# A change to a kernel

A Trainium2 kernel in raw Bass. Each change is traced through the code before it is run; then its result is given, and at the end why.

## The inputs

The reference program's inputs, by name, type and shape:

~~~text
L0_attn_hidden_states: float32 [8, 1024, 256]
L0_attn_cos: float32 [256, 16]
L0_attn_sin: float32 [256, 16]
L0_attn_wq: float32 [256, 256]
L0_attn_bq: float32 [256]
L0_attn_wk: float32 [256, 256]
L0_attn_wv: float32 [256, 256]
L0_attn_bv: float32 [256]
L0_attn_wo: float32 [256, 256]
L0_attn_bo: float32 [256]
L0_ffn_gate_w: float32 [16, 256]
L0_ffn_Wg: float32 [16, 512, 256]
L0_ffn_Wu: float32 [16, 512, 256]
L0_ffn_Wd: float32 [16, 256, 512]
L0_ffn_Ws_g: float32 [512, 256]
L0_ffn_Ws_u: float32 [512, 256]
L0_ffn_Ws_d: float32 [256, 512]
~~~

## The kernel

This version passes the check below. Parts that the changes do not touch are left out, as marked.

~~~python
import concourse.bass as bass
from concourse import mybir
from contextlib import ExitStack
F32 = mybir.dt.float32
BF16 = mybir.dt.bfloat16
FR = mybir.dt.float32r
I32 = mybir.dt.int32
U32 = mybir.dt.uint32
ALU = mybir.AluOpType
ACT = mybir.ActivationFunctionType
AX = mybir.AxisListType
P = 128
QUAD = 32
EPS = 1e-5
NEWTON_STEPS = 3
RSQRT_MAGIC = float(0x5F3759DF)
D, F, E = 256, 512, 16
class Tally:
    def __init__(self, sem, base=0):
        self.sem, self.base, self.n = sem, base, 0
    def inc(self, instruction):
        instruction.then_inc(self.sem, 1)
        self.n += 1
    def wait(self, engine):
        engine.wait_ge(self.sem, self.base + self.n)
# ... lines 26 to 38 left out
RSQRT_STEPS = 3 + 3 * NEWTON_STEPS
def three(nc, out, hi, lo, stationary, moving, first, last):
    a_hi, a_lo = hi[0][stationary], lo[0][stationary]
    b_hi, b_lo = hi[1][moving], lo[1][moving]
    nc.tensor.matmul(out, a_hi, b_hi, start=first, stop=False)
    nc.tensor.matmul(out, a_hi, b_lo, start=False, stop=False)
    return nc.tensor.matmul(out, a_lo, b_hi, start=False, stop=last)
def attention(nc, d, ident, SC, B):
    H, NH, HD = 256, 16, 16
    T = 1024
    TT = T // P
    G = NH // 4
    KH = H // P
    STEPS = G * 2 * TT
    UNITS = 2 * G
    LEAD, LAG = 12, 2
    ROPE_TILES = 2
    ROT = 4
    RING = 3
    P_STEPS = 3
    LAST = B * STEPS
    CHECKS = 32 * UNITS * B
    TILES = (6, 7, 0, 1, 2, 3, 4, 5)
    BESIDE = {0: (-1, "aot", 0, 0), 1: (-1, "aot", 1, 0), 2: (0, "qT", 2, 0), 3: (0, "v", 7), 4: (0, "qT", 2, 1),
              5: (-1, "proj", 0), 6: (0, "q2", 1), 7: (-1, "aot", 0, 1), 8: (-1, "aot", 1, 1), 9: (-1, "proj", 1),
              10: (-1, "proj", 2), 11: (-1, "proj", 3), 12: (-1, "proj", 4), 13: (-1, "proj", 5), 14: (0, "q2", 2),
              15: (0, "qT", 3, 0), 16: (-1, "proj", 6), 17: (0, "qT", 3, 1), 18: (-1, "proj", 7), 19: (1, "xt", 0, 0),
              20: (1, "xt", 1, 0), 21: (1, "xt", 0, 1), 22: (0, "q2", 3), 23: (1, "xt", 1, 1), 24: (1, "q", 6), 25: (1, "k", 6),
              26: (1, "q", 7), 27: (1, "k", 7), 28: (1, "q", 0), 29: (1, "k", 0), 30: (0, "q2", 4), 31: (1, "q", 1),
              32: (1, "k", 1), 33: (1, "q", 2), 34: (1, "k", 2), 35: (1, "q", 3), 36: (1, "k", 3), 37: (-1, "x2t", 0, 0),
              38: (0, "q2", 5), 39: (-1, "x2t", 1, 0), 40: (1, "q", 4), 41: (-1, "x2t", 0, 1), 42: (-1, "x2t", 1, 1),
              43: (1, "k", 4), 44: (1, "q", 5), 45: (1, "k", 5), 46: (0, "q2", 6), 47: (-1, "lg", 0), 48: (-1, "lg", 1),
              49: (1, "qT", 0, 0), 50: (1, "qT", 0, 1), 51: (1, "v", 0), 52: (1, "v", 1), 53: (1, "v", 2), 54: (0, "q2", 7),
              55: (1, "v", 3), 56: (1, "qT", 1, 0), 57: (1, "qT", 1, 1), 58: (1, "v", 4), 59: (1, "v", 5), 60: (1, "v", 6),
              62: (1, "q2", 0)}
    FIRST = {61: (1, "v", 0), 52: (1, "v", 1), 53: (1, "v", 2), 55: (1, "v", 3), 56: (1, "qT", 1, 0), 57: (1, "qT", 1, 1),
             58: (1, "v", 4), 59: (1, "v", 5), 60: (1, "v", 6), 62: (1, "q2", 0)}
    def beside(V):
        b, S = V // STEPS, V % STEPS
        out = []
        if V >= 11 and S % 8 == 3:
            unit = (V - 11) // 8
            out.append(("ot", unit // UNITS, unit % UNITS))
        table = BESIDE if V >= 0 else FIRST
        if S in table:
            more, kind, *rest = table[S]
            if 0 <= b + more < B:
                out.append((kind, b + more, *rest))
        return out
    HEAD = ([("xt", 0, h, half) for half in range(2) for h in range(KH)]
            + [(n, 0, i) for i in TILES for n in ("q", "k")]
            + [("qT", 0, 0, 0), ("qT", 0, 0, 1), ("bo",)])
    TAIL = ([("ot", B - 1, UNITS - 1)] + [("aot", B - 1, h, half) for half in range(2) for h in range(KH)]
            + [("proj", B - 1, i) for i in range(TT)] + [("x2t", B - 1, h, half) for half in range(2) for h in range(KH)]
            + [("lg", B - 1, half) for half in range(2)])
    ORDER = HEAD + [item for V in range(-LEAD, LAST)
                    for item in ([("ex", V, j) for j in range(4)] if V >= 0 else []) + beside(V)] + TAIL
    PLACE = {item: n for n, item in enumerate(ORDER)}
    assert len(PLACE) == len(ORDER)
    def done(item):
        return PLACE[item] + 1
    def check(m):
        unit, n = m // 32, m % 32
        return unit, (2, 3, 0, 1)[n % 4], n // 4 % 2, 4 * (unit % 2) + n // 8
    ctx = ExitStack()
    with ctx:
        def sb(name, shape, dt):
            return ctx.enter_context(nc.sbuf_tensor("sb_" + name, shape, dt))
        def sem(name):
            return ctx.enter_context(nc.semaphore(name))
        identb = sb("identb", [P, P], BF16)
        WH = sb("WH", [P, KH, 4 * H], FR)
        WL = sb("WL", [P, KH, 4 * H], FR)
# ... lines 112 to 115 left out
        b_q = sb("b_q", [P, H], F32)
        QS = [sb(f"QS{n}", [P, H], F32) for n in range(2)]
        cs_in = sb("cs_in", [P, 2, ROPE_TILES, HD], F32)
        cosb = sb("cosb", [P, ROPE_TILES, HD], BF16)
        sinb = sb("sinb", [P, ROPE_TILES, HD], BF16)
        XA = sb("XA", [P, TT, H], F32)
        XR = sb("XR", [P, TT, H], F32)
        XN2 = sb("XN2", [P, TT, H], F32)
        XH = sb("XH", [P, KH, T], FR)
        XL = sb("XL", [P, KH, T], FR)
        XT = sb("XT", [P, KH, T], F32)
        AH = sb("AH", [P, KH, T], FR)
        AL = sb("AL", [P, KH, T], FR)
        QP = [sb(f"QP{n}", [P, TT, NH, QUAD], BF16) for n in range(2)]
        KP = sb("KP", [P, TT, NH, QUAD], BF16)
        QT = [sb(f"QT{g}", [P, T], BF16) for g in range(G)]
        KT = [sb(f"KT{g}", [P, T], BF16) for g in range(G)]
        VA = [sb(f"VA{n}", [P, TT, NH, QUAD], F32) for n in range(2)]
        PR = [sb(f"PR{n}", [P, 4, 512], F32) for n in range(P_STEPS)]
        OT = sb("OT", [P, 512], F32)
        AR = sb("AR", [P, 16, HD + 1], F32)
        AO = sb("AO", [P, TT, H], F32)
        W_raw = AO[:].rearrange("p a c -> p (a c)").rearrange("p (k n) -> p k n", k=KH)
        PJ = [sb(f"PJ{n}", [P, H], F32) for n in range(4)]
        LG = sb("LG", [P, TT, E], F32)
        MX = sb("MX", [P, 2, 2, 4, 4], F32)
        rest = sb("rest", [P, 4, 4], F32)
        RD = sb("RD", [P, 16], F32)
# ... lines 144 to 149 left out
        powers = sb("powers", [P, TT, E], F32)
        top = sb("top", [P, TT], F32)
        total = sb("total", [P, TT], F32)
        rt1 = sb("rt1", [P, ROPE_TILES, NH, HD], BF16)
        rt2 = sb("rt2", [P, ROPE_TILES, NH, HD], BF16)
        act_scratch = sb("act_scratch", [P, 1], F32)
        ring = [ctx.enter_context(nc.psum_tensor(f"ring{i}", [P, 512], F32)) for i in range(RING)]
        rot = [ctx.enter_context(nc.psum_tensor(f"rot{i}", [P, 512], F32)) for i in range(ROT)]
        pv_bank = ctx.enter_context(nc.psum_tensor("pv", [P, 512], F32))
# ... lines 159 to 177 left out
        rope_done = sem("rope_done")
        ring_full = sem("ring_full")
        ring_done = sem("ring_done")
        rot_full = sem("rot_full")
        rot_done = sem("rot_done")
        maxima_ready = sem("maxima_ready")
        parts_ready = sem("parts_ready")
        pv_done = sem("pv_done")
        ot_ready = sem("ot_ready")
        recip_ready = sem("recip_ready")
        ao_ready = sem("ao_ready")
        q_biased = sem("q_biased")
# ... lines 190 to 193 left out
        N_CONST = 7
        block = ctx.enter_context(nc.Block())
        @block.sync
        def _(sp):
            def rows(name, b):
                return d[name][bass.ds(b * T, T), :].rearrange("(i p) h -> p i h", p=P)
            sp.dma_start(XA[:], rows("x", 0)).then_inc(xa_in, 16)
            sp.dma_start(ident[:], d["ident"]).then_inc(ident_in, 16)
            for n, name in enumerate(("wq", "wk", "wv", "wo")):
                sp.dma_start(W_raw[:, :, H * n:H * n + H], d[name].rearrange("(k p) n -> p k n", p=P)).then_inc(w_in, 16)
            sp.dma_start(b_q[:], d["bq"].partition_broadcast(P)).then_inc(const_in, 16)
            for k in range(KH):
                sp.dma_start(bv_in[:, k:k + 1], d["bv"][P * k:P * k + P].rearrange("(p o) -> p o", o=1)).then_inc(const_in, 16)
            sp.dma_start(b_o[:], d["bo"].partition_broadcast(P)).then_inc(const_in, 16)
            sp.dma_start(cs_in[:, 0], d["cos"].rearrange("(i p) h -> p i h", p=P)).then_inc(const_in, 16)
            sp.dma_start(cs_in[:, 1], d["sin"].rearrange("(i p) h -> p i h", p=P)).then_inc(const_in, 16)
            sp.dma_start(gw[:], d["gwT"].rearrange("(k p) e -> p k e", p=P)).then_inc(const_in, 16)
            def load_next(b):
                sp.wait_ge(rot_done, done(("xt", b - 1, 1, 1)))
                sp.dma_start(XA[:], rows("x", b)).then_inc(xa_in, 16)
            def store_x1(b):
                sp.wait_ge(x1_ready, TT * (b + 1))
                sp.dma_start(rows("out", b), XR[:]).then_inc(x1_out, 16)
            def store_xn2(b):
                for h in range(2):
                    sp.wait_ge(xn2_ready[h], 2 * (b + 1))
                sp.dma_start(rows("xn2", b), XN2[:]).then_inc(xn2_out, 16)
            sp.dma_start(XR[:], rows("x", 0)).then_inc(xr_in, 16)
            load_next(1)
            for b in range(B):
                if b:
                    store_x1(b - 1)
                if b + 2 < B:
                    load_next(b + 2)
                if b:
                    store_xn2(b - 1)
                    sp.wait_ge(x1_out, 16 * b)
                    sp.wait_ge(xn2_out, 16 * b)
                    sp.dma_start(XR[:], rows("x", b)).then_inc(xr_in, 16)
            store_x1(B - 1)
            store_xn2(B - 1)
            sp.wait_ge(x1_out, 16 * B)
            sp.wait_ge(xn2_out, 16 * B)
        @block.gpsimd
        def _(pool):
            own = Tally(pool_own)
            for n in range(2):
                own.inc(nc.gpsimd.memset(VA[n][:], 0.0))
                own.wait(pool)
                nc.gpsimd.memset(VA[n][:, :, :, HD:HD + 1], 1.0).then_inc(fills, 1)
            def rope(b):
                pool.wait_ge(rot_done, done(("k", b, 7)))
                pool.wait_ge(q_biased, TT * b + 2)
                for n, A in enumerate((QP[b % 2], KP)):
                    if n:
                        pool.wait_ge(rope_done, 2 * b + 1)
                    a = A[:, TT - ROPE_TILES:TT, :, 0:HD]
                    h = HD // 2
                    def over(c, lo, hi):
                        return c[:, :, lo:hi].unsqueeze(2).to_broadcast([P, ROPE_TILES, NH, hi - lo])
                    nc.gpsimd.tensor_tensor(rt1[:], a, over(cosb, 0, HD), ALU.mult)
                    nc.gpsimd.tensor_tensor(rt2[:, :, :, 0:h], a[:, :, :, h:HD], over(sinb, 0, h), ALU.mult)
                    own.inc(nc.gpsimd.tensor_tensor(rt2[:, :, :, h:HD], a[:, :, :, 0:h], over(sinb, h, HD), ALU.mult))
                    own.wait(pool)
                    nc.gpsimd.tensor_tensor(a, rt1[:], rt2[:], ALU.add).then_inc(rope_done, 1)
            def clear_maxima(b):
                own.inc(nc.gpsimd.memset(QP[b % 2][:, :, :, HD:HD + 3], 0.0))
                own.wait(pool)
            def split_maxima(unit):
                b, g, qh = unit // UNITS, unit % UNITS // 2, unit % 2
                to = [QP[b % 2][:, 4 * qh:4 * qh + 4, 4 * g:4 * g + 4, HD + n].rearrange("p t j -> p j t") for n in range(3)]
                whole = MX[:, unit % 2, 0]
                pool.wait_ge(maxima_ready, unit + 1)
                own.inc(nc.gpsimd.tensor_copy(to[0], whole))
                own.wait(pool)
                own.inc(nc.gpsimd.tensor_tensor(rest[:], whole, to[0], ALU.subtract))
                own.wait(pool)
                own.inc(nc.gpsimd.tensor_copy(to[1], rest[:]))
                own.wait(pool)
                own.inc(nc.gpsimd.tensor_tensor(rest[:], rest[:], to[1], ALU.subtract))
                own.wait(pool)
                nc.gpsimd.tensor_copy(to[2], rest[:]).then_inc(parts_ready, 1)
            def split(item, hi, lo, ready):
                _, b, h, half = item
                c = slice(512 * half, 512 * half + 512)
                pool.wait_ge(rot_done, done(item))
                own.inc(nc.gpsimd.tensor_copy(hi[:, h, c], XT[:, h, c]))
                own.wait(pool)
                nc.gpsimd.tensor_tensor(lo[:, h, c], XT[:, h, c], hi[:, h, c].bitcast(F32), ALU.subtract).then_inc(ready, 1)
            def bias_q(b, i):
                pool.wait_ge(rot_done, done(("q", b, i)))
                n = TILES.index(i)
                out = QP[b % 2][:, i, :, 0:HD]
                nc.gpsimd.tensor_tensor(out, QS[n % 2][:].rearrange("p (h c) -> p h c", c=HD),
                                        b_q[:].rearrange("p (h c) -> p h c", c=HD), ALU.add).then_inc(q_biased, 1)
            def add_projection(b, i):
                pool.wait_ge(rot_done, done(("proj", b, i)))
                pool.wait_ge(bias_ready, TT // 2 * (b + 1))
                nc.gpsimd.tensor_tensor(XR[:, i, :], XR[:, i, :], PJ[i % 4][:], ALU.add).then_inc(x1_ready, 1)
            def add_bias(b, n):
                pool.wait_ge(xr_in, 16 * (b + 1))
                x = XR[:, 2 * n:2 * n + 2, :]
                nc.gpsimd.tensor_tensor(x, x, b_o[:].unsqueeze(1).to_broadcast([P, 2, H]), ALU.add).then_inc(bias_ready, 1)
            def normalise(n, b, out, src, ready, quarter):
                pool.wait_ge(rstd_ready[n], b)
                i = slice(2 * quarter, 2 * quarter + 2)
                shape = [P, 2, H]
                own.inc(nc.gpsimd.tensor_tensor(out[:, i, :], src[:, i, :], mv[n][:, i, 0:1].to_broadcast(shape),
                                                ALU.subtract))
                own.wait(pool)
                nc.gpsimd.tensor_tensor(out[:, i, :], out[:, i, :], rstd[n][:, i].unsqueeze(2).to_broadcast(shape),
                                        ALU.mult).then_inc(ready[quarter // 2], 1)
            def scale(unit):
                b, g, qh = unit // UNITS, unit % UNITS // 2, unit % 2
                pool.wait_ge(recip_ready, unit + 1)
                nc.gpsimd.tensor_tensor(
                    AO[:, 4 * qh:4 * qh + 4, 64 * g:64 * g + 64].rearrange("p t (j c) -> p t j c", c=HD),
                    AR[:, :, 0:HD].rearrange("p (t j) c -> p t j c", j=4),
                    RD[:].rearrange("p (t j) -> p t j", j=4).unsqueeze(3).to_broadcast([P, 4, 4, HD]),
                    ALU.mult).then_inc(ao_ready, 1)
            pool.wait_ge(ident_in, 16)
            pool.wait_ge(const_in, 16 * N_CONST)
            pool.wait_ge(const_ready, 1)
            for i in TILES:
                bias_q(0, i)
                if i == TILES[1]:
                    rope(0)
            pool.wait_ge(rot_done, done(("bo",)))
            nc.gpsimd.tensor_tensor(b_o[:], b_o[:], PJ[0][:], ALU.add).then_inc(bo_ready, 1)
            pool.wait_ge(bo_ready, 1)
            for n in range(TT // 2):
# ... lines 325 to 354 left out
        def _(dve):
            own = Tally(dve_own)
            for A in (*QP, KP):
                own.inc(nc.vector.memset(A[:], 0.0))
            own.wait(dve)
            own.inc(nc.vector.memset(KP[:, :, :, HD:HD + 3], -1.0))
            def gather_stats(src, tiles):
                for i in tiles:
                    own.inc(nc.vector.bn_stats(stats[:, i, :], src[:, i, :]))
            def merge_stats(n, tiles):
                own.wait(dve)
                for i in tiles:
                    own.inc(nc.vector.bn_aggr(mv[n][:, i, :], stats[:, i, :]))
            def newton(n, k):
                own.wait(dve)
                step = rsqrt_step(nc, k, rstd[n][:], nt1[:], nt2[:], mv[n][:, :, 1])
                if k == RSQRT_STEPS - 1:
                    step.then_inc(rstd_ready[n], 1)
                else:
                    own.inc(step)
            def normalise(n, b, out, src, ready):
                dve.wait_ge(rstd_ready[n], b)
                for i in range(TT):
                    step = nc.vector.tensor_scalar(out[:, i, :], src[:, i, :], mv[n][:, i, 0:1], rstd[n][:, i:i + 1],
                                                   ALU.subtract, ALU.mult)
                    if i % 2:
                        step.then_inc(ready[i // (TT // 2)], 1)
            def split(item, hi, lo, ready):
                _, b, h, half = item
                c = slice(512 * half, 512 * half + 512)
                dve.wait_ge(rot_done, done(item))
                own.inc(nc.vector.tensor_copy(hi[:, h, c], XT[:, h, c]))
                own.wait(dve)
                nc.vector.tensor_tensor(lo[:, h, c], XT[:, h, c], hi[:, h, c].bitcast(F32), ALU.subtract).then_inc(ready, 1)
            def maximum(m):
                unit, j, half, qt = check(m)
                dve.wait_ge(ring_full, m + 1)
                nc.vector.reduce_max(MX[:, unit % 2, half, j, qt % 4:qt % 4 + 1], ring[m % RING][:], AX.X
                                     ).then_inc(ring_done, 1)
            def join_halves(unit):
                dve.wait_ge(ring_done, 32 * (unit + 1))
                nc.vector.tensor_tensor(MX[:, unit % 2, 0], MX[:, unit % 2, 0], MX[:, unit % 2, 1],
                                        ALU.max).then_inc(maxima_ready, 1)
            def weighted(unit):
                dve.wait_ge(rot_done, done(("ot", unit // UNITS, unit % UNITS)))
                nc.vector.reciprocal(RD[:], AR[:, :, HD]).then_inc(recip_ready, 1)
            def shift_logits(b):
                dve.wait_ge(rot_done, done(("lg", b, 1)))
                own.inc(nc.vector.reduce_max(top[:], LG[:], AX.X))
                own.wait(dve)
                nc.vector.tensor_tensor(shifted[:], LG[:], top[:].unsqueeze(2).to_broadcast([P, TT, E]),
                                        ALU.subtract).then_inc(shifted_ready, 1)
            def finish_gates(b):
                dve.wait_ge(powers_ready, b + 1)
                own.inc(nc.vector.reduce_sum(total[:], powers[:], AX.X))
                own.wait(dve)
                own.inc(nc.vector.reciprocal(total[:], total[:]))
                own.wait(dve)
                own.inc(nc.vector.tensor_tensor(SC[:, :, b * E:b * E + E], powers[:],
                                                total[:].unsqueeze(2).to_broadcast([P, TT, E]), ALU.mult))
# ... lines 415 to 496 left out
        def _(act):
            act.wait_ge(w_in, 64)
            nc.scalar.copy(WH[:], W_raw[:]).then_inc(wh_ready, 1)
            def empty(item):
                n = PLACE[item]
                R = rot[n % ROT]
                kind = item[0]
                act.wait_ge(rot_full, n + 1)
                if kind == "ex":
                    _, V, j = item
                    if j == 0 and V >= P_STEPS:
                        act.wait_ge(pv_done, V - P_STEPS + 1)
                    out = nc.scalar.activation(PR[V % P_STEPS][:, j, :], R[:], ACT.Exp, scale=0.25)
                elif kind in ("xt", "aot", "x2t"):
                    _, b, h, half = item
                    if kind == "xt" and b >= 2:
                        act.wait_ge(as_ready, 4 * (b - 1))
                    if kind == "x2t" and b + 2 < B:
                        act.wait_ge(xs_ready, 4 * (b + 3))
                    elif kind == "x2t":
                        act.wait_ge(as_ready, 4 * (b + 1))
                    out = nc.scalar.copy(XT[:, h, 512 * half:512 * half + 512], R[:])
                elif kind == "q":
                    _, b, i = item
                    n = TT * b + TILES.index(i)
                    if n >= 2:
                        act.wait_ge(q_biased, n - 1)
                    out = nc.scalar.copy(QS[n % 2][:], R[:, 0:H])
                elif kind == "k":
                    _, b, i = item
                    out = nc.scalar.copy(KP[:, i, :, 0:HD], R[:, 0:H].rearrange("p (h c) -> p h c", c=HD))
                elif kind == "qT":
                    _, b, g, n = item
                    out = nc.scalar.copy((QT, KT)[n][g][:], R[:].bitcast(BF16))
                elif kind == "v":
                    _, b, i = item
                    if i == 0:
                        act.wait_ge(fills, 2)
                    out = nc.scalar.copy(VA[b % 2][:, i, :, 0:HD], R[:, 0:H].rearrange("p (h c) -> p h c", c=HD))
                elif kind == "q2":
# ... lines 537 to 539 left out
                elif kind == "ot":
                    unit = UNITS * item[1] + item[2]
                    if unit:
                        act.wait_ge(ao_ready, unit)
                    out = nc.scalar.copy(AR[:], R[:].rearrange("p (a c) -> p a c", c=QUAD)[:, :, 0:HD + 1])
                elif kind == "bo":
                    out = nc.scalar.copy(PJ[0][:], R[:, 0:H])
                elif kind == "proj":
                    _, b, i = item
                    if TT * b + i >= 4:
                        act.wait_ge(x1_ready, TT * b + i - 3)
                    elif i == 0:
                        act.wait_ge(bo_ready, 1)
                    out = nc.scalar.copy(PJ[i % 4][:], R[:, 0:H])
                elif kind == "lg":
                    _, b, half = item
                    if b:
                        act.wait_ge(shifted_ready, b)
                    out = nc.scalar.copy(LG[:, 4 * half:4 * half + 4, :], R[:, 0:4 * E].rearrange("p (t e) -> p t e", e=E))
                out.then_inc(rot_done, 1)
            def evacuate(unit):
                act.wait_ge(pv_done, 8 * (unit + 1))
                nc.scalar.copy(OT[:], pv_bank[:]).then_inc(ot_ready, 1)
            def gate_powers(b):
                act.wait_ge(shifted_ready, b + 1)
                nc.scalar.activation(powers[:], shifted[:], ACT.Exp).then_inc(powers_ready, 1)
            act.wait_ge(ident_in, 16)
# ... lines 567 to 584 left out
        def _(pe):
            pe.wait_ge(ident_in, 16)
            def bank(item):
                n = PLACE[item]
                if n >= ROT:
                    pe.wait_ge(rot_done, n - ROT + 1)
                return rot[n % ROT]
            def turned(R, src, h, half):
                for m in range(4):
                    out = nc.tensor.transpose(R[:, P * m:P * m + P], src[:, 4 * half + m, P * h:P * h + P], ident[:])
                return out
            def fill(item):
                R = bank(item)
# ... lines 598 to 602 left out
                elif kind == "aot":
                    _, b, h, half = item
                    pe.wait_ge(ao_ready, UNITS * b + UNITS - 1 + half)
                    out = turned(R, AO, h, half)
                elif kind == "x2t":
# ... lines 608 to 620 left out
                    for k in range(KH):
                        out = nc.tensor.matmul(R[:, 0:H], bv[:, k, :], W_raw[:, k, 3 * H:4 * H], start=(k == 0),
                                               stop=(k == KH - 1))
                elif kind == "qT":
                    _, b, g, n = item
                    A = (QP[b % 2], KP)[n]
                    pe.wait_ge(rope_done, 2 * (b + 1))
                    pe.wait_ge(q_biased, TT * (b + 1))
                    pe.wait_ge(rot_done, done(("k", b, 5)))
                    for m in range(TT):
                        out = nc.tensor.transpose(R[:].bitcast(BF16)[:, P * m:P * m + P],
                                                  A[:, m, 4 * g:4 * g + 4, :].rearrange("p h c -> p (h c)"), identb[:])
                elif kind == "q2":
                    _, b, n = item
                    g, qh = n // 2, n % 2
                    pe.wait_ge(parts_ready, UNITS * b + n + 1)
                    for m in range(4):
                        out = nc.tensor.transpose(R[:].bitcast(BF16)[:, P * m:P * m + P],
                                                  QP[b % 2][:, 4 * qh + m, 4 * g:4 * g + 4, :].rearrange("p h c -> p (h c)"),
                                                  identb[:])
                elif kind == "ot":
                    pe.wait_ge(ot_ready, UNITS * item[1] + item[2] + 1)
                    for m in range(4):
                        out = nc.tensor.transpose(R[:, P * m:P * m + P], OT[:, P * m:P * m + P], ident[:])
# ... lines 645 to 650 left out
                elif kind == "lg":
                    _, b, half = item
                    pe.wait_ge(rot_done, done(("x2t", b, 1, half)))
                    for m in range(4):
                        i = 4 * half + m
                        for h in range(KH):
                            out = nc.tensor.matmul(R[:, E * m:E * m + E], XT[:, h, P * i:P * i + P], gw[:, h, :],
                                                   start=(h == 0), stop=(h == KH - 1))
                out.then_inc(rot_full, 1)
            def head(j):
                return slice(QUAD * j, QUAD * j + QUAD)
            def score_rows(m):
                unit, j, half, qt = check(m)
                b, g = unit // UNITS, unit % UNITS // 2
                if m % 64 == 0:
                    pe.wait_ge(rot_done, done(("qT", b, g, 1)))
                if m >= RING:
                    pe.wait_ge(ring_done, m - RING + 1)
                r = head(j)
                nc.tensor.matmul(ring[m % RING][:], QT[g][r, P * qt:P * qt + P], KT[g][r, 512 * half:512 * half + 512],
                                 start=True, stop=True, tile_position=(r.start, 0)).then_inc(ring_full, 1)
            def score_turned(V, j):
                unit = V // 8
                b, g, qh, kt = unit // UNITS, unit % UNITS // 2, unit % 2, V % 8
                if kt == 0 and j == 0:
                    pe.wait_ge(rot_done, done(("q2", b, unit % UNITS)))
                R = bank(("ex", V, j))
                r = head(j)
                nc.tensor.matmul(R[:], KT[g][r, P * kt:P * kt + P], QT[g][r, 512 * qh:512 * qh + 512], start=True, stop=True,
                                 tile_position=(r.start, 0)).then_inc(rot_full, 1)
            def weigh_values(V):
                unit, kt = V // 8, V % 8
                b, g = unit // UNITS, unit % UNITS // 2
                if kt == 0 and unit:
                    pe.wait_ge(ot_ready, unit)
                pe.wait_ge(rot_done, done(("ex", V, 3)))
                for j in range(4):
                    out = nc.tensor.matmul(pv_bank[head(j), :], VA[b % 2][:, kt, 4 * g + j, :], PR[V % P_STEPS][:, j, :],
                                           start=(kt == 0), stop=(kt == TT - 1))
                out.then_inc(pv_done, 1)
# ... lines 691 to 714 left out
KD, KF = D // P, F // P
CAP = 128
def feed_forward(nc, d, ident, SC, WT, IX, W, WH, WL, shared_out, B, shared):
    T = 1024
    TT = T // P
    BE = B * E
    CT = 4 if shared else B // 2
    N = CT * P
    HALVES = 2
    K = HALVES if shared else 2 * HALVES
    R = B if shared else E // 2
    ROUNDS = CAP // 8
    SHARED_STORES = 16 * B * HALVES // 2
    tag = "sh_" if shared else "ex_"
    ctx = ExitStack()
    with ctx:
        def sb(name, shape, dt):
            return ctx.enter_context(nc.sbuf_tensor(tag + name, shape, dt))
        def sem(name):
            return ctx.enter_context(nc.semaphore(tag + name))
        XG = [sb(f"XG{c}", [P, CT, D], F32) for c in range(2)]
        XH = [sb(f"XH{c}", [P, KD, N], FR) for c in range(2)]
        XL = [sb(f"XL{c}", [P, KD, N], FR) for c in range(2)]
        GL = [sb(f"GL{c}", [P, N], F32) for c in range(2)]
        HF = [sb(f"HF{c}", [P, N], F32) for c in range(2)]
        HH = [sb(f"HH{c}", [P, KF, N], FR) for c in range(2)]
        HL = [sb(f"HL{c}", [P, KF, N], FR) for c in range(2)]
        YS = [sb(f"YS{c}", [P, CT, D], F32) for c in range(2)]
# ... lines 743 to 752 left out
        else:
            rows_in = sb("rows_in", [P, B], U32)
            rows_out = sb("rows_out", [P, B], U32)
            WC = [sb(f"WC{q}", [P, B], F32) for q in range(2)]
            pool_scratch = sb("pool_scratch", [P, 1], F32)
        gu = [ctx.enter_context(nc.psum_tensor(f"{tag}gu{i}", [P, 2, 512], F32)) for i in range(2)]
        turned = ctx.enter_context(nc.psum_tensor(f"{tag}turned", [P, KD, 512], F32))
        y = ctx.enter_context(nc.psum_tensor(f"{tag}y", [P, 2, 512], F32))
# ... lines 761 to 785 left out
        own_sem = sem("own")
        block = ctx.enter_context(nc.Block())
        def groups(engine, body):
            body(0, True, R == 1)
            if R > 2:
                with engine.Fori(1, R - 1) as r:
                    body(r, False, False)
            if R > 1:
                body(R - 1, False, True)
        Y_INC = CT if not shared else 1
        X_INC = 16 if shared else 16 * CT
        def expert(r, k):
            return 2 * r + k // HALVES
        def weights_at(e):
            if e is None:
                return [d["SgT"], d["SuT"], d["SdT"]]
            return [d["WgT"][bass.ds(e * D, D), :], d["WuT"][bass.ds(e * D, D), :], d["WdT"][bass.ds(e * F, F), :]]
        def load_weights(sp, e):
            for i, src in enumerate(weights_at(e)):
                sp.dma_start(W[i][:], src.rearrange("(k p) n -> p k n", p=P)).then_inc(w_in[i], 16)
        def turn_of(e):
            if shared:
                return 0 if e is None else 1
            return e - 1
# ... lines 810 to 812 left out
                def rows(name, n):
                    return d[name][bass.ds(n * N, N), :].rearrange("(i p) h -> p i h", p=P)
                def load(r, k):
                    n = r * K + k
                    if not (isinstance(n, int) and n < 2):
                        sp.wait_ge(turned_full, n - 1)
                    sp.dma_start(XG[k % 2][:], rows("xn2", n)).then_inc(x_in[k % 2], 16)
                def load_x1(r, k):
                    n = r * K + k
                    if not (isinstance(n, int) and n < 2):
                        sp.wait_ge(ys_ready, n - 1)
                    sp.dma_start(X1[k % 2][:], rows("out", n)).then_inc(x1_in[k % 2], 16)
                def store(r, k):
                    n = r * K + k
                    sp.wait_ge(ys_ready, n + 1)
                    sp.dma_start(rows("out", n), YS[k % 2][:]).then_inc(y_out[k % 2], 16)
# ... lines 829 to 835 left out
                def group(r, first, last):
                    for k in range(K):
                        if not (last and k >= K - 2):
                            load(r if k < K - 2 else r + 1, (k + 2) % K)
                        if not (first and k == 0):
                            store(r if k else r - 1, (k - 1) % K)
                        if not (last and k == K - 1):
                            load_x1(r if k < K - 1 else r + 1, (k + 1) % K)
# ... lines 844 to 847 left out
                def load_next(e):
                    if not (isinstance(e, int) and e == 0):
                        sp.wait_ge(wl_ready, 3 * (turn_of(e) + 1))
                    load_weights(sp, e + 1)
# ... lines 852 to 858 left out
        def _(pool):
            if shared:
                return
            def settle(own):
                if not isinstance(own.base, int) or own.base + own.n > 0:
                    own.wait(pool)
                own.inc(nc.gpsimd.tensor_tensor(pool_scratch[:], ident[:, 0:1], ident[:, 0:1], ALU.mult))
            def take_rows(IC, e, own, taken):
                settle(own)
                nc.gpsimd.tensor_copy(IC[:], IX[:, :, bass.ds(e, 1)].rearrange("p b a -> p (b a)")
                                      ).then_inc(taken, 1)
                pool.wait_ge(taken, e + 1)
# ... lines 871 to 908 left out
            HEAD = own.n
            PER = 2 * K + 2 * (K // HALVES)
            def group(r, first, last):
                own = Tally(settled, HEAD if first else HEAD + r * PER - 1)
                for k in range(K):
                    if not (last and k >= K - 2):
                        gather(r if k < K - 2 else r + 1, (k + 2) % K, own)
                    if not (first and k == 0):
                        scatter(r if k else r - 1, (k - 1) % K, own)
# ... lines 918 to 924 left out
            def split_weights(e, q, i):
                act.wait_ge(w_in[i], 16 * (turn_of(e) + 1))
                nc.scalar.copy(WH[q][i][:], W[i][:]).then_inc(wh_ready, 1)
            def split_tokens(r, k):
                n = r * K + k
                act.wait_ge(turned_full, n + 1)
                nc.scalar.copy(XH[k % 2][:], turned[:, :, 0:N]).then_inc(xh_ready, 1)
            def gelu(n, f):
                act.wait_ge(gu_full, KF * n + f + 1)
                nc.scalar.activation(GL[f % 2][:], gu[f % 2][:, 0, 0:N], ACT.Gelu).then_inc(gelu_ready, 1)
            def high(n, k, f):
                act.wait_ge(hf_ready, KF * n + f + 1)
                nc.scalar.copy(HH[k % 2][:, f, :], HF[f % 2][:]).then_inc(hh_ready, 1)
# ... lines 938 to 972 left out
        def _(dve):
            def split_weights(e, q, i):
                dve.wait_ge(wh_ready, 3 * turn_of(e) + i + 1)
                nc.vector.tensor_tensor(WL[q][i][:], W[i][:], WH[q][i][:].bitcast(F32),
                                        ALU.subtract).then_inc(wl_ready, 1)
            def take_scores(e, q):
                if not (isinstance(e, int) and e < 2):
                    dve.wait_ge(ys_ready, Y_INC * HALVES * (e - 1))
                nc.vector.tensor_copy(WC[q][:], WT[:, :, bass.ds(e, 1)].rearrange("p b a -> p (b a)")
                                      ).then_inc(wc_ready, 1)
            def split_tokens(r, k):
                n = r * K + k
                dve.wait_ge(xh_ready, n + 1)
                nc.vector.tensor_tensor(XL[k % 2][:], turned[:, :, 0:N], XH[k % 2][:].bitcast(F32),
                                        ALU.subtract).then_inc(xl_ready, 1)
            def product(n, f):
                i = KF * n + f
                if not (isinstance(i, int) and i < 2):
                    dve.wait_ge(hl_ready, i - 1)
                dve.wait_ge(gelu_ready, i + 1)
                nc.vector.tensor_tensor(HF[f % 2][:], GL[f % 2][:], gu[f % 2][:, 1, 0:N], ALU.mult).then_inc(hf_ready, 1)
            def low(n, k, f):
                dve.wait_ge(hh_ready, KF * n + f + 1)
                nc.vector.tensor_tensor(HL[k % 2][:, f, :], HF[f % 2][:], HH[k % 2][:, f, :].bitcast(F32),
                                        ALU.subtract).then_inc(hl_ready, 1)
# ... lines 998 to 1015 left out
            CHUNKS = R * K
            TURNS = -(-ROUNDS // CHUNKS)
            def select(s, part, own):
                own.wait(dve)
                if part == 0:
                    nc.vector.memset(dve_scratch[:], 0.0)
                    own.inc(nc.vector.max(v8[:], sct[:]))
                elif part == 1:
                    nc.vector.tensor_copy(vals[:, bass.ds(8 * s, 8)], v8[:])
                    own.inc(nc.vector.max_index(i8[:], v8[:], sct[:]))
                else:
                    nc.vector.tensor_copy(inds[:, bass.ds(8 * s, 8)], i8[:])
                    own.inc(nc.vector.match_replace(sct[:], v8[:], sct[:], -1.0))
# ... lines 1029 to 1091 left out
            def turn_tokens(r, k):
                n = r * K + k
                pe.wait_ge(x_in[k % 2], X_INC * (r * (K // 2) + k // 2 + 1))
                if not (isinstance(n, int) and n == 0):
                    pe.wait_ge(xl_ready, n)
                for c in range(KD):
                    for t in range(CT):
                        out = nc.tensor.transpose(turned[:, c, P * t:P * t + P], XG[k % 2][:, t, P * c:P * c + P], ident[:])
                out.then_inc(turned_full, 1)
            def up(n, k, q, f):
                i = KF * n + f
                if not (isinstance(i, int) and i < 2):
                    pe.wait_ge(hf_ready, i - 1)
                for m in range(2):
                    for c in range(KD):
                        out = three(nc, gu[f % 2][:, m, 0:N], (WH[q][m], XH[k % 2]), (WL[q][m], XL[k % 2]),
                                    (slice(None), c, slice(P * f, P * f + P)), (slice(None), c, slice(None)),
                                    c == 0, c == KD - 1)
                out.then_inc(gu_full, 1)
            def weight_set(k):
                return 1 if shared else k // HALVES % 2
            def need_weights(r, k, i):
                if shared and isinstance(r, int) and r == 0 and k == 0:
                    pe.wait_ge(wl_ready, i)
                if not shared and not (isinstance(r, int) and expert(r, k) == 0):
                    pe.wait_ge(wl_ready, 3 * turn_of(expert(r, k)) + i)
# ... lines 1118 to 1158 left out
def program(nc, d, B):
    with ExitStack() as ctx:
        SC = ctx.enter_context(nc.sbuf_tensor("gate_scores", [P, 1024 // P, B * E], F32))
        WT = ctx.enter_context(nc.sbuf_tensor("taken_scores", [P, B, E], F32))
        IX = ctx.enter_context(nc.sbuf_tensor("taken_rows", [P, B, E], U32))
        ident = ctx.enter_context(nc.sbuf_tensor("identity", [P, P], F32))
        attention(nc, d, ident, SC, B)
        shapes = [[P, KD, F], [P, KD, F], [P, KF, D]]
        W = [ctx.enter_context(nc.sbuf_tensor(f"weights{i}", shape, F32)) for i, shape in enumerate(shapes)]
        WH, WL = [[[ctx.enter_context(nc.sbuf_tensor(f"weights_{part}{q}{i}", shape, FR)) for i, shape in enumerate(shapes)]
                   for q in range(2)] for part in ("high", "low")]
        shared_out = [ctx.enter_context(nc.semaphore(f"shared_out{c}")) for c in range(2)]
        feed_forward(nc, d, ident, SC, WT, IX, W, WH, WL, shared_out, B, True)
        feed_forward(nc, d, ident, SC, WT, IX, W, WH, WL, shared_out, B, False)
def kernel(**inputs):
# ... lines 1174 to 1177 left out
    B, T, H = a["hidden_states"].shape
# ... lines 1179 to 1190 left out
    d = {n: nc.dram_tensor(n, v.shape, mybir.dt.from_np(v.dtype), kind="ExternalInput").ap() for n, v in arrays.items()}
    d["xn2"] = nc.dram_tensor("xn2", (B * T, H), F32, kind="Internal").ap()
    d["out"] = nc.dram_tensor("out", (B * T, H), F32, kind="ExternalOutput").ap()
# ... lines 1194 to 1197 left out
~~~

## The check

Each version is built for the chip and then run in the instruction-level simulator with its race detector on. The run must end, and the outputs must be finite and agree with the reference within bounds. A version can fail by a data race, a semaphore race, a deadlock, NaN or inf, wrong values, a read of memory that it has not written, or a refusal by the build. The simulator fills memory that was never written with NaN and refuses most reads of bytes that still belong to an earlier tile.

## Change 1, to the kernel above

~~~diff
--- before.py
+++ after.py
@@ -59,19 +59,19 @@
     LAST = B * STEPS
     CHECKS = 32 * UNITS * B
     TILES = (6, 7, 0, 1, 2, 3, 4, 5)
-    BESIDE = {0: (-1, "aot", 0, 0), 1: (-1, "aot", 1, 0), 2: (0, "qT", 2, 0), 3: (0, "v", 7), 4: (0, "qT", 2, 1),
+    BESIDE = {0: (-1, "aot", 0, 0), 1: (-1, "aot", 1, 0), 3: (0, "v", 7),
               5: (-1, "proj", 0), 6: (0, "q2", 1), 7: (-1, "aot", 0, 1), 8: (-1, "aot", 1, 1), 9: (-1, "proj", 1),
               10: (-1, "proj", 2), 11: (-1, "proj", 3), 12: (-1, "proj", 4), 13: (-1, "proj", 5), 14: (0, "q2", 2),
-              15: (0, "qT", 3, 0), 16: (-1, "proj", 6), 17: (0, "qT", 3, 1), 18: (-1, "proj", 7), 19: (1, "xt", 0, 0),
+              16: (-1, "proj", 6), 18: (-1, "proj", 7), 19: (1, "xt", 0, 0),
               20: (1, "xt", 1, 0), 21: (1, "xt", 0, 1), 22: (0, "q2", 3), 23: (1, "xt", 1, 1), 24: (1, "q", 6), 25: (1, "k", 6),
               26: (1, "q", 7), 27: (1, "k", 7), 28: (1, "q", 0), 29: (1, "k", 0), 30: (0, "q2", 4), 31: (1, "q", 1),
               32: (1, "k", 1), 33: (1, "q", 2), 34: (1, "k", 2), 35: (1, "q", 3), 36: (1, "k", 3), 37: (-1, "x2t", 0, 0),
               38: (0, "q2", 5), 39: (-1, "x2t", 1, 0), 40: (1, "q", 4), 41: (-1, "x2t", 0, 1), 42: (-1, "x2t", 1, 1),
               43: (1, "k", 4), 44: (1, "q", 5), 45: (1, "k", 5), 46: (0, "q2", 6), 47: (-1, "lg", 0), 48: (-1, "lg", 1),
-              49: (1, "qT", 0, 0), 50: (1, "qT", 0, 1), 51: (1, "v", 0), 52: (1, "v", 1), 53: (1, "v", 2), 54: (0, "q2", 7),
-              55: (1, "v", 3), 56: (1, "qT", 1, 0), 57: (1, "qT", 1, 1), 58: (1, "v", 4), 59: (1, "v", 5), 60: (1, "v", 6),
+              51: (1, "v", 0), 52: (1, "v", 1), 53: (1, "v", 2), 54: (0, "q2", 7),
+              55: (1, "v", 3), 58: (1, "v", 4), 59: (1, "v", 5), 60: (1, "v", 6),
               62: (1, "q2", 0)}
-    FIRST = {61: (1, "v", 0), 52: (1, "v", 1), 53: (1, "v", 2), 55: (1, "v", 3), 56: (1, "qT", 1, 0), 57: (1, "qT", 1, 1),
+    FIRST = {61: (1, "v", 0), 52: (1, "v", 1), 53: (1, "v", 2), 55: (1, "v", 3),
              58: (1, "v", 4), 59: (1, "v", 5), 60: (1, "v", 6), 62: (1, "q2", 0)}
     def beside(V):
         b, S = V // STEPS, V % STEPS
@@ -87,7 +87,7 @@
         return out
     HEAD = ([("xt", 0, h, half) for half in range(2) for h in range(KH)]
             + [(n, 0, i) for i in TILES for n in ("q", "k")]
-            + [("qT", 0, 0, 0), ("qT", 0, 0, 1), ("bo",)])
+            + [("bo",)])
     TAIL = ([("ot", B - 1, UNITS - 1)] + [("aot", B - 1, h, half) for half in range(2) for h in range(KH)]
             + [("proj", B - 1, i) for i in range(TT)] + [("x2t", B - 1, h, half) for half in range(2) for h in range(KH)]
             + [("lg", B - 1, half) for half in range(2)])
@@ -126,8 +126,8 @@
         XT = sb("XT", [P, KH, T], F32)
         AH = sb("AH", [P, KH, T], FR)
         AL = sb("AL", [P, KH, T], FR)
-        QP = [sb(f"QP{n}", [P, TT, NH, QUAD], BF16) for n in range(2)]
-        KP = sb("KP", [P, TT, NH, QUAD], BF16)
+        QP = [sb(f"QP{n}", [P, G, TT, 4, QUAD], BF16) for n in range(2)]
+        KP = sb("KP", [P, G, TT, 4, QUAD], BF16)
         QT = [sb(f"QT{g}", [P, T], BF16) for g in range(G)]
         KT = [sb(f"KT{g}", [P, T], BF16) for g in range(G)]
         VA = [sb(f"VA{n}", [P, TT, NH, QUAD], F32) for n in range(2)]
@@ -150,8 +150,8 @@
         powers = sb("powers", [P, TT, E], F32)
         top = sb("top", [P, TT], F32)
         total = sb("total", [P, TT], F32)
-        rt1 = sb("rt1", [P, ROPE_TILES, NH, HD], BF16)
-        rt2 = sb("rt2", [P, ROPE_TILES, NH, HD], BF16)
+        rt1 = sb("rt1", [P, ROPE_TILES, G, 4, HD], BF16)
+        rt2 = sb("rt2", [P, ROPE_TILES, G, 4, HD], BF16)
         act_scratch = sb("act_scratch", [P, 1], F32)
         ring = [ctx.enter_context(nc.psum_tensor(f"ring{i}", [P, 512], F32)) for i in range(RING)]
         rot = [ctx.enter_context(nc.psum_tensor(f"rot{i}", [P, 512], F32)) for i in range(ROT)]
@@ -182,6 +182,7 @@
         rot_done = sem("rot_done")
         maxima_ready = sem("maxima_ready")
         parts_ready = sem("parts_ready")
+        qk_turned = [sem(f"qk_turned{g}") for g in range(G)]
         pv_done = sem("pv_done")
         ot_ready = sem("ot_ready")
         recip_ready = sem("recip_ready")
@@ -218,9 +219,23 @@
                 for h in range(2):
                     sp.wait_ge(xn2_ready[h], 2 * (b + 1))
                 sp.dma_start(rows("xn2", b), XN2[:]).then_inc(xn2_out, 16)
+            def turn_heads(b, g):
+                sp.wait_ge(rope_done, 2 * ROPE_TILES * (b + 1))
+                sp.wait_ge(q_biased, TT * (b + 1))
+                sp.wait_ge(rot_done, done(("k", b, 5)))
+                if b:
+                    sp.wait_ge(rot_full, done(("ex", STEPS * (b - 1) + 16 * g + 15, 3)))
+                for A, out in ((QP[b % 2], QT[g]), (KP, KT[g])):
+                    sp.dma_start_transpose(out[:].rearrange("p (m t) -> p m t", t=P),
+                                           A[:, g].rearrange("p t j c -> p (t j c)")).then_inc(qk_turned[g], 16)
             sp.dma_start(XR[:], rows("x", 0)).then_inc(xr_in, 16)
             load_next(1)
+            for g in range(G):
+                turn_heads(0, g)
             for b in range(B):
+                n = UNITS * b
+                if b:
+                    turn_heads(b, G - 1)
                 if b:
                     store_x1(b - 1)
                 if b + 2 < B:
@@ -230,6 +245,9 @@
                     sp.wait_ge(x1_out, 16 * b)
                     sp.wait_ge(xn2_out, 16 * b)
                     sp.dma_start(XR[:], rows("x", b)).then_inc(xr_in, 16)
+                if b < B - 1:
+                    for g in range(G - 1):
+                        turn_heads(b + 1, g)
             store_x1(B - 1)
             store_xn2(B - 1)
             sp.wait_ge(x1_out, 16 * B)
@@ -246,22 +264,25 @@
                 pool.wait_ge(q_biased, TT * b + 2)
                 for n, A in enumerate((QP[b % 2], KP)):
                     if n:
-                        pool.wait_ge(rope_done, 2 * b + 1)
-                    a = A[:, TT - ROPE_TILES:TT, :, 0:HD]
+                        pool.wait_ge(rope_done, ROPE_TILES * (2 * b + 1))
                     h = HD // 2
-                    def over(c, lo, hi):
-                        return c[:, :, lo:hi].unsqueeze(2).to_broadcast([P, ROPE_TILES, NH, hi - lo])
-                    nc.gpsimd.tensor_tensor(rt1[:], a, over(cosb, 0, HD), ALU.mult)
-                    nc.gpsimd.tensor_tensor(rt2[:, :, :, 0:h], a[:, :, :, h:HD], over(sinb, 0, h), ALU.mult)
-                    own.inc(nc.gpsimd.tensor_tensor(rt2[:, :, :, h:HD], a[:, :, :, 0:h], over(sinb, h, HD), ALU.mult))
+                    def over(c, t, lo, hi):
+                        return c[:, t, lo:hi].unsqueeze(1).unsqueeze(1).to_broadcast([P, G, 4, hi - lo])
+                    for t in range(ROPE_TILES):
+                        a = A[:, :, TT - ROPE_TILES + t, :, 0:HD]
+                        nc.gpsimd.tensor_tensor(rt1[:, t], a, over(cosb, t, 0, HD), ALU.mult)
+                        nc.gpsimd.tensor_tensor(rt2[:, t, :, :, 0:h], a[:, :, :, h:HD], over(sinb, t, 0, h), ALU.mult)
+                        own.inc(nc.gpsimd.tensor_tensor(rt2[:, t, :, :, h:HD], a[:, :, :, 0:h], over(sinb, t, h, HD), ALU.mult))
                     own.wait(pool)
-                    nc.gpsimd.tensor_tensor(a, rt1[:], rt2[:], ALU.add).then_inc(rope_done, 1)
+                    for t in range(ROPE_TILES):
+                        a = A[:, :, TT - ROPE_TILES + t, :, 0:HD]
+                        nc.gpsimd.tensor_tensor(a, rt1[:, t], rt2[:, t], ALU.add).then_inc(rope_done, 1)
             def clear_maxima(b):
-                own.inc(nc.gpsimd.memset(QP[b % 2][:, :, :, HD:HD + 3], 0.0))
+                own.inc(nc.gpsimd.memset(QP[b % 2][:].rearrange("p g t j c -> p (g t j) c")[:, :, HD:HD + 3], 0.0))
                 own.wait(pool)
             def split_maxima(unit):
                 b, g, qh = unit // UNITS, unit % UNITS // 2, unit % 2
-                to = [QP[b % 2][:, 4 * qh:4 * qh + 4, 4 * g:4 * g + 4, HD + n].rearrange("p t j -> p j t") for n in range(3)]
+                to = [QP[b % 2][:, g, 4 * qh:4 * qh + 4, :, HD + n].rearrange("p t j -> p j t") for n in range(3)]
                 whole = MX[:, unit % 2, 0]
                 pool.wait_ge(maxima_ready, unit + 1)
                 own.inc(nc.gpsimd.tensor_copy(to[0], whole))
@@ -283,9 +304,9 @@
             def bias_q(b, i):
                 pool.wait_ge(rot_done, done(("q", b, i)))
                 n = TILES.index(i)
-                out = QP[b % 2][:, i, :, 0:HD]
-                nc.gpsimd.tensor_tensor(out, QS[n % 2][:].rearrange("p (h c) -> p h c", c=HD),
-                                        b_q[:].rearrange("p (h c) -> p h c", c=HD), ALU.add).then_inc(q_biased, 1)
+                out = QP[b % 2][:, :, i, :, 0:HD]
+                nc.gpsimd.tensor_tensor(out, QS[n % 2][:].rearrange("p (g j c) -> p g j c", j=4, c=HD),
+                                        b_q[:].rearrange("p (g j c) -> p g j c", j=4, c=HD), ALU.add).then_inc(q_biased, 1)
             def add_projection(b, i):
                 pool.wait_ge(rot_done, done(("proj", b, i)))
                 pool.wait_ge(bias_ready, TT // 2 * (b + 1))
@@ -357,7 +378,7 @@
             for A in (*QP, KP):
                 own.inc(nc.vector.memset(A[:], 0.0))
             own.wait(dve)
-            own.inc(nc.vector.memset(KP[:, :, :, HD:HD + 3], -1.0))
+            own.inc(nc.vector.memset(KP[:].rearrange("p g t j c -> p (g t j) c")[:, :, HD:HD + 3], -1.0))
             def gather_stats(src, tiles):
                 for i in tiles:
                     own.inc(nc.vector.bn_stats(stats[:, i, :], src[:, i, :]))
@@ -524,10 +545,7 @@
                     out = nc.scalar.copy(QS[n % 2][:], R[:, 0:H])
                 elif kind == "k":
                     _, b, i = item
-                    out = nc.scalar.copy(KP[:, i, :, 0:HD], R[:, 0:H].rearrange("p (h c) -> p h c", c=HD))
-                elif kind == "qT":
-                    _, b, g, n = item
-                    out = nc.scalar.copy((QT, KT)[n][g][:], R[:].bitcast(BF16))
+                    out = nc.scalar.copy(KP[:, :, i, :, 0:HD], R[:, 0:H].rearrange("p (g j c) -> p g j c", j=4, c=HD))
                 elif kind == "v":
                     _, b, i = item
                     if i == 0:
@@ -621,22 +639,13 @@
                     for k in range(KH):
                         out = nc.tensor.matmul(R[:, 0:H], bv[:, k, :], W_raw[:, k, 3 * H:4 * H], start=(k == 0),
                                                stop=(k == KH - 1))
-                elif kind == "qT":
-                    _, b, g, n = item
-                    A = (QP[b % 2], KP)[n]
-                    pe.wait_ge(rope_done, 2 * (b + 1))
-                    pe.wait_ge(q_biased, TT * (b + 1))
-                    pe.wait_ge(rot_done, done(("k", b, 5)))
-                    for m in range(TT):
-                        out = nc.tensor.transpose(R[:].bitcast(BF16)[:, P * m:P * m + P],
-                                                  A[:, m, 4 * g:4 * g + 4, :].rearrange("p h c -> p (h c)"), identb[:])
                 elif kind == "q2":
                     _, b, n = item
                     g, qh = n // 2, n % 2
                     pe.wait_ge(parts_ready, UNITS * b + n + 1)
                     for m in range(4):
                         out = nc.tensor.transpose(R[:].bitcast(BF16)[:, P * m:P * m + P],
-                                                  QP[b % 2][:, 4 * qh + m, 4 * g:4 * g + 4, :].rearrange("p h c -> p (h c)"),
+                                                  QP[b % 2][:, g, 4 * qh + m].rearrange("p j c -> p (j c)"),
                                                   identb[:])
                 elif kind == "ot":
                     pe.wait_ge(ot_ready, UNITS * item[1] + item[2] + 1)
@@ -663,7 +672,7 @@
                 unit, j, half, qt = check(m)
                 b, g = unit // UNITS, unit % UNITS // 2
                 if m % 64 == 0:
-                    pe.wait_ge(rot_done, done(("qT", b, g, 1)))
+                    pe.wait_ge(qk_turned[g], 32 * (b + 1))
                 if m >= RING:
                     pe.wait_ge(ring_done, m - RING + 1)
                 r = head(j)
~~~

### Trace

1. The diff, hunk by hunk.
- `BESIDE`, `FIRST`, `HEAD`: all `"qT"` items are dropped, so `ORDER`, `PLACE` and the `rot` bank numbering shift.
- `QP`, `KP` become `[P, G, TT, 4, QUAD]`, and `rt1`, `rt2` become `[P, 2, G, 4, HD]`. The bytes are the same.
- New semaphores `qk_turned[0..3]`.
- SP gains `turn_heads`: four waits, then two `dma_start_transpose`, reading `QP[b % 2]` and `KP`, writing `QT[g]` and `KT[g]`.
- `rope` runs per tile, and `rope_done` rises by 4 a batch.
- `clear_maxima`, `split_maxima`, `bias_q`, the DVE memset of -1, the ACT `"k"` copy and the PE `"q2"` transposes are re-indexed.
- The `"qT"` branches on ACT and PE are removed.
- `score_rows` waits on `qk_turned[g]` for `32 * (b + 1)`.

2. Shapes and legality. `A[:, g]` is `[128, 8, 4, 32]` bf16 and contiguous, 1024 elements a partition. Block m is tile m with four heads of 32 columns. The destination `[128, 8, 128]` receives the same blocks the PE transposes made. The Trainium skill (DMA: Bandwidth & Descriptors) asks for an HWDGE queue, an SBUF destination, a 2-byte dtype and a partition count that is a multiple of 16. All four hold, and all transposes come from SP, one stream. Whether the builder maps a 2-D source onto this 3-D destination block by block, the Trainium skill does not say. The new compute operands have three free dims at most. In `bias_q`, `g j c` of 256 columns gives head 4g+j, as before.

3. `rope_done`. Each batch adds 2 for `QP` and 2 for `KP`. The middle wait is 2 for b=0 and 6 for b=1; `turn_heads` waits 4 and 8. These counts agree.

4. `qk_turned[g]`. Two DMAs of 16 each batch, waited at 32 then 64, always the full sum. Batch b's pair is issued only after `rot_full` shows batch b-1's last `"ex"` of group g, which follows the earlier wait. No partial count can satisfy it.

5. Waits lost with `"qT"`. PE loses `rope_done`, `q_biased` and `rot_done` of `("k", b, 5)`; SP takes all three. `score_rows` loses its `rot_done` wait. PE also loses something unwritten: it used to read `KP` and `QP` in its own program order, so later writers of those buffers were ordered behind the reads through `rot_full`. The readers are now DMAs, and `qk_turned` reports them.

6. Overwriting `QT[g]`, `KT[g]`. The last reader in batch b-1 is `("ex", 64(b-1)+16g+15, 3)`, and `sp.wait_ge(rot_full, done(...))` covers it. The last ACT `"q2"` write, item `2g+1`, precedes that unit's `score_turned`, which waits for it on `rot_done`. The `"q2"` copy of batch b follows `parts_ready`, `maxima_ready`, `ring_full`, and the `score_rows` that waited on `qk_turned[g]`. That chain closes both directions.

7. Can `split_maxima` or the next `"k"` copy overtake the DMA reads? `split_maxima` writes `QP[b % 2][:, g, ...]` after the maxima of group g, hence after `qk_turned[g]`; other groups now lie in separate bytes. `KP` is one buffer. Its next writer is `("k", b+1, 6)` at S=25, which writes tile 6 of all four groups. The read of `KP[:, 3]` by `turn_heads(b, 3)` must be complete before then. The only printed wait on `qk_turned[3]` is `score_rows` at m = 256b+192, unit 6.

8. When does unit 6's `score_rows` run? The PE main loop, lines 691 to 714, is left out. The printed tables bound it: 32 checks a unit over 8 steps is 4 a step, and `LEAD = 12` starts `ORDER` at V=-12. With that lead, unit u's checks run at V = 8u-12 to 8u-5. This fits `("q2", u)` at S = 8u-2: 6, 14, 22, up to 54, and 62 for the next batch. Unit 6 starts at S=36 and unit 4 at S=20. So `qk_turned[0..2]` are waited before S=25, and `qk_turned[3]` is not. `ring` has 3 slots and `MX` two, so the checks cannot run a further unit and a half ahead.

9. Does another path order the group 3 read before `("k", b+1, 6)`? The copy itself waits only for `rot_full`, and only PE waits on `qk_turned`, so a path from `qk_turned` must run through PE.
- b=0: SP issues `turn_heads(0, 3)`, then reaches `load_next(2)` if B > 2, whose `xa_in` feeds `("xt", 2, ...)` a whole batch later. Nothing PE needs before V=25 comes from SP after that transpose. `XA` for batch 1 was issued before it.
- b=1: `turn_heads(1, 3)` is issued after V=63; the later `store_x1`, `load_next` and `XR` load have their own semaphores. The same skill page warns that HWDGE completion is not FIFO per issuing engine, and none of these semaphores is waited for at the new counts before `("k", 2, 6)` at V=89.
- SP itself never waits on `qk_turned`.
In the passing code `("qT", b, 3, 1)` sat at S=17, before S=25 on PE, and that closed the edge. The slot is gone and no wait replaces it. `nc.scalar.copy(KP[:, :, i, :, 0:HD], ...)` for tiles 6, 7, 0, 1 and 2 (S=25 to 34) and the Pool `rope` write of `KP` are unordered against the DMA read of `KP[:, 3]`. `load_next(1)` is unconditional, so B is at least 2 and the pair exists at V=25. In time the DMA probably ends first, yet no semaphore says so.

10. `QP` has two copies. `bias_q(b+2, ...)` rewrites `QP[b % 2]` a batch after `qk_turned[3]` was waited on, through `rot_done`. This one is ordered. The call sites of `clear_maxima` on Pool are left out.

11. Deadlock on SP? `load_next(1)` needs `("xt", 0, 1, 1)` in `HEAD`; then `turn_heads(0, g)` needs only `HEAD` work. At b=0: `load_next(2)` needs V=23, then `turn_heads(1, g)` needs V=45 (`("k", 1, 5)`) and V=15, 31, 47. PE first needs `qk_turned[0]` at 64 at V=52. At b=1: `turn_heads(1, 3)` needs V=63 and is wanted at V=100; `store_x1(0)` needs V=82; `store_xn2(0)` precedes the `"x2t"` items near V=101 to 106; `turn_heads(2, 0)` needs V=109 and is wanted at V=116. Every SP wait is met earlier than PE depends on it, so no cycle appears.

12. Initial fills. The DVE memsets of `QP`, `KP` and the -1 columns reach the DMA through Pool's `const_ready` wait and `q_biased`, if DVE raises `const_ready` after them; those lines are left out, so this stays open and minor.

13. Weighing. Counts, layouts and the SP order hold. The builder's treatment of the transpose shapes is unknown and carries a modest chance of refusal. The fault that follows from the printed lines is the missing edge between the transpose reading `KP[:, 3]` and ACT's `"k"` copy of the next batch, present on every schedule from V=25. The race detector should report it as a data race.

Verdict before the run: it fails with a data race (chance of passing: 14 in 100).

### Result

The version failed with a data race.

~~~text
RaceCondition: Single-core race (core 0)
WRITE(sb_KP) without proper synchronization with prior op READ(sb_KP) that updates qk_turned3 to 32, but this WRITE only waited on qk_turned3 >= 0. The prior op is SDMA packets on HWDGE queue of SP (qSPDynamicHW) engines 0,1,2,3,4,5,6,7,8,9,10,11,12,13,14,15 (#22 on engine 0).
Prior Instruction I-87 :  SP DmaTransposeAnt out=[dt.bfloat16@sb_KT3_set:[[1024, 128], [128, 8], [1, 128]]] in=[dt.bfloat16@sb_KP_set+3072:[[4096, 128], [1, 1024]]] tile_src_rows=16 tile_src_cols=128  update:S[qk_turned3]+=16
Current Instruction I-7707 : ACT TensorCopy wait:S[rot_full]>=145 out=[dt.bfloat16@sb_KP_set+768:[[4096, 128], [1024, 4], [32, 4], [1, 16]]] in=[dt.float32@rot0_set:[[512, 128], [1, 256]]]  update:S[rot_done]++1
~~~

## Trying a fix

Step 9 of the trace found this. I-87 is the KP half of `turn_heads(0, 3)`, reading `KP[:, 3]` (+3072). I-7707 is ACT's copy of tile 6 (+768), `("k", 1, 6)`, with `qk_turned3 >= 0`. ACT must first wait for the previous batch's full counts.

~~~diff
--- before.py
+++ after.py
@@ -546,4 +546,7 @@
                 elif kind == "k":
                     _, b, i = item
+                    if b and i == TILES[0]:
+                        for g in range(G):
+                            act.wait_ge(qk_turned[g], 32 * b)
                     out = nc.scalar.copy(KP[:, :, i, :, 0:HD], R[:, 0:H].rearrange("p (g j c) -> p g j c", j=4, c=HD))
                 elif kind == "v":
~~~

Tile 6 is each batch's first `KP` write, so waiting there for `32 * b` on all four semaphores covers the later copies, and Pool's `rope` through `rot_done`. Increments of batch b need `("k", b, 5)`, so they come after these waits. SP issues batch b-1's transposes from earlier work, so no cycle appears. The main risk is a hidden fault: how the 2-D source maps onto the 3-D destination, or an ordering in the left-out loops. Chance of passing: 83 in 100.

The patched version passed the check.

The pass confirms that the added waits order the transposes' reads of `KP` before the next batch's copies, without deadlock, in the simulator; the patched version was not run on a chip. It cures the fault and keeps the change. ACT now waits there until all eight transposes of batch b-1 have landed, the `QP` ones included. The run does not show whether the waits for groups 0 to 2 were needed.

## Why change 1 failed

The deciding rule is the checker's: a write must be ordered after a prior read of the same bytes. The Trainium skill (DMA: Bandwidth & Descriptors) states that only a DMA's full completion count shows that it has landed. Before the change, `("qT", b, 3, 1)` at slot 17 preceded slot 25 on PE, so `rot_full` carried that order.

On a chip the hazard is real: a late transpose would put the next batch's keys into `KT[3]`, though the DMA likely ends first (not run).

The trace in hindsight. Steps 7 and 9 decided it. Step 8 inferred the timing of `score_rows` from `LEAD` and the `"q2"` slots, since the PE main loop is left out. The message bears it out for group 3. The pass shows no fault at the points that steps 10 and 12 leave open, but their lines stay left out. It settles step 2's doubt: the builder accepts the transpose shapes and the values agree. Step 11's finding of no deadlock holds. The `rope` write named in step 9 is ordered in the patched version through `rot_done`.

To carry over. When a read of a reused buffer moves from an engine's instruction stream to a DMA, list every later writer of those bytes. Check that each compute write among them is ordered after the DMA's full completion count through some chain of waits, since the engine's program order no longer covers the read.
